# A change to a kernel

A Trainium2 kernel in Tile. Each change is traced through the code before it is run; then its result is given, and at the end why.

## The inputs

From the reference program:

~~~python
kernel_name = 'mk_adaln_d1_jaxref_r8_268de6'
~~~

The reference program's inputs, by name, type and shape:

~~~text
L0_attn_x: float32 [4, 512, 128]
L0_attn_norm_w: float32 [128]
L0_attn_in_w: float32 [512, 128]
L0_attn_in_b: float32 [512]
L0_attn_dwa_k: float32 [256, 1, 4]
L0_attn_dwa_b: float32 [256]
L0_attn_A: float32 [256, 16]
L0_attn_Bm: float32 [16, 256]
L0_attn_sym_k: float32 [256, 1, 9]
L0_attn_sym_b: float32 [256]
L0_attn_pw_w: float32 [256, 256]
L0_attn_pw_b: float32 [256]
L0_attn_ha_w: float32 [128, 256]
L0_attn_ha_b: float32 [128]
L0_attn_hb_w: float32 [128, 256]
L0_attn_hb_b: float32 [128]
L0_attn_fuse_w: float32 [256, 256]
L0_attn_fuse_b: float32 [256]
L0_attn_out_w: float32 [128, 256]
L0_attn_out_b: float32 [128]
L0_ffn_router_w: float32 [160, 128]
L0_ffn_expert_bias: float32 [160]
L0_ffn_w_gate: float32 [160, 64, 128]
L0_ffn_w_down: float32 [160, 128, 64]
L0_ffn_w_gate_shared: float32 [64, 128]
L0_ffn_w_down_shared: float32 [128, 64]
L0_c: float32 [4, 128]
L0_wmod: float32 [128, 768]
~~~

## The kernel

This version passes the check below.

~~~python
from contextlib import ExitStack, nullcontext
import concourse.bass as bass
import concourse.tile as tile
from concourse import mybir
from concourse._compat import with_exitstack
from concourse.bass import ds, ts
from concourse.masks import make_identity
F32 = mybir.dt.float32
BF16 = mybir.dt.bfloat16
I32 = mybir.dt.int32
U32 = mybir.dt.uint32
AF = mybir.ActivationFunctionType
ALU = mybir.AluOpType
AX = mybir.AxisListType
PSUM = bass.MemoryType.PSUM
P = 128
B, L, D = 4, 512, 128
DI, DS, DC = 256, 16, 4
KS = 2 * DC + 1
PAD = KS // 2
E, INTER, TOPK = 160, 64, 8
ROUTED_SCALE = 2.5
BLK = 64
NPAIR = E // 2
NOV = 56
GP = 8
OWN = E * BLK
ROWS = OWN + NOV * P
NGO = NPAIR // GP
NCH, ECH = 4, E // 4
JCH = ECH // 2
NT = L // P
MARK = 2.0**23
VECS = {}
MATS = {}
def _columns(table, widths):
    at = 0
    for name, n in widths:
        table[name] = slice(at, at + n)
        at += n
    return at
NVEC = _columns(
    VECS,
    [
        ("cT", B), ("norm_w", 1), ("in_b", 4), ("dwa_k", 2 * DC), ("dwa_b", 2), ("sym_k", 2 * KS),
        ("sym_b", 2), ("pw_b", 2), ("ha_b", 1), ("hb_b", 1), ("fuse_b", 2),
    ],
)
NMAT = _columns(
    MATS,
    [
        ("out_wT", 2 * D), ("router_wT", E), ("w_gsT", INTER), ("A", 2 * DS), ("BmT", 2 * DS),
        ("in_wT", 2 * DI), ("pw_w", 2 * DI), ("ha_wT", DI), ("hb_wT", DI),
        ("fuse_wT", 2 * DI),
    ],
)
NKEEP = MATS["BmT"].stop
@with_exitstack
def adaln_block(
    ctx: ExitStack, tc: tile.TileContext, x_rows, vecs, wmod, mats, lines, w_gd, w_dsT, w_ov, out_rows
):
    nc = tc.nc
    const = ctx.enter_context(tc.tile_pool(name="const", bufs=1))
    work = ctx.enter_context(tc.tile_pool(name="work", bufs=2))
    moe = ctx.enter_context(tc.tile_pool(name="moe", bufs=2))
    ps_m = [ctx.enter_context(tc.tile_pool(name=f"ps_m{i}", bufs=2, space=PSUM)) for i in range(2)]
    ps_x = ctx.enter_context(tc.tile_pool(name="ps_x", bufs=2, space=PSUM))
    ps_y = ctx.enter_context(tc.tile_pool(name="ps_y", bufs=2, space=PSUM))
    dram = ctx.enter_context(tc.tile_pool(name="dram", bufs=1, space=bass.MemoryType.DRAM))
    def rows_of(t, b):
        return t[ds(b * L, L), :].rearrange("(t p) f -> p t f", t=NT)
    def bank(i, name):
        return ps_m[i % 2].tile([P, 512], F32, tag="a", name=name)
    def tiles(ap):
        return ap.rearrange("p (t f) -> p t f", t=NT)
    def own(b, shape, dtype, tag, name):
        return work.tile(shape, dtype, tag=f"{tag}{b % 2}", name=f"{name}_{b}", bufs=1)
    def resident(g, shape, name):
        return const.tile(shape, F32, tag=f"w{g}", name=name)
    x_sb = [work.tile([P, NT, D], F32, tag="base", name=f"x{b}", bufs=B) for b in range(B)]
    vec = const.tile([P, NVEC], F32, name="vec")
    nc.sync.dma_start(vec, vecs)
    nc.sync.dma_start(x_sb[0], rows_of(x_rows, 0))
    early = resident(NGO - 2, [P, 2 * GP * P], "early")
    zero, silu_t, wmod_sb = early[:, 0 : 4 * D], early[:, ds(4 * D, 4 * D)], early[:, ds(8 * D, 6 * D)]
    nc.scalar.dma_start(wmod_sb, wmod)
    mat0 = resident(NGO - 1, [P, NMAT - NKEEP], "mat0")
    nc.sync.dma_start(mat0, mats[:, ds(NKEEP, NMAT - NKEEP)])
    mat = const.tile([P, NKEEP], F32, name="mat")
    nc.sync.dma_start(mat, mats[:, 0:NKEEP])
    line = own(1, [1, E + D], F32, "low", "line")
    nc.scalar.dma_start(line, lines)
    wds = const.tile([INTER, D], F32, name="wds")
    nc.scalar.dma_start(wds, w_dsT)
    nc.sync.dma_start(x_sb[1], rows_of(x_rows, 1))
    nc.vector.memset(zero, 0.0)
    tables, results = [], []
    for i in range(2):
        t = dram.tile([ROWS, D], F32, tag=f"table{i}", name=f"table{i}")
        tables.append(t)
        t = dram.tile([ROWS, D], F32, tag=f"result{i}", name=f"result{i}")
        results.append(t)
    def clear(i):
        nc.sync.dma_start(
            tables[i].rearrange("(p i r) f -> p i (r f)", p=P, r=4),
            zero.unsqueeze(1).to_broadcast([P, ROWS // P // 4, 4 * D]),
        )
    clear(0)
    for b in range(2, B):
        nc.sync.dma_start(x_sb[b], rows_of(x_rows, b))
    clear(1)
    def v(name, i=0):
        at = VECS[name].start + i
        return vec[:, at : at + 1]
    def m(name):
        at = MATS[name]
        if at.start < NKEEP:
            return mat[:, at]
        return mat0[:, at.start - NKEEP : at.stop - NKEEP]
    ident = const.tile([P, P], F32, name="ident")
    make_identity(nc, ident)
    ones_e = const.tile([P, E], F32, name="ones_e")
    nc.vector.memset(ones_e, 1.0)
    ones = ones_e[0:1, 0:P]
    minus_half = const.tile([P, NT], F32, name="minus_half")
    nc.vector.memset(minus_half, -0.5)
    epsilon = {}
    for eps in (1e-5, 1e-6):
        epsilon[eps] = const.tile([P, 1], F32, tag=f"eps{eps}", name=f"eps{len(epsilon)}")
        nc.vector.memset(epsilon[eps], eps)
    ones16 = const.tile([P, P], BF16, name="ones16")
    nc.vector.memset(ones16, 1.0)
    tri = const.tile([P, P], BF16, name="tri")
    nc.gpsimd.affine_select(
        out=tri, in_=ones16, compare_op=ALU.is_gt, fill=0.0, base=0, pattern=[[1, P]], channel_multiplier=-1
    )
    mark = const.tile([P, P], BF16, name="mark")
    nc.vector.tensor_scalar_mul(mark, ident, MARK)
    i_e = own(1, [P, E], I32, "s", "i_e")
    nc.gpsimd.iota(i_e, pattern=[[1, E]], base=0, channel_multiplier=0)
    i_q = const.tile([P, 1], I32, name="i_q")
    nc.gpsimd.iota(i_q, pattern=[[0, 1]], base=0, channel_multiplier=1)
    key_own = const.tile([P, E], F32, name="key_own")
    nc.vector.tensor_copy(key_own, i_e)
    far = const.tile([P, E], F32, name="far")
    nc.vector.tensor_scalar(far, key_own, -float(BLK), float(OWN - BLK), ALU.mult, ALU.add)
    nc.vector.tensor_scalar_mul(key_own, key_own, 2.0**15 + BLK)
    iota_q = const.tile([P, 1], F32, name="iota_q")
    nc.vector.tensor_copy(iota_q, i_q)
    short = const.tile([1, 2], I32, name="short")
    silu_c = const.tile([P, B], F32, name="silu_c")
    nc.scalar.activation(silu_c, vec[:, VECS["cT"]], AF.Silu)
    silu_t = silu_t.rearrange("p (b c) -> p b c", b=B)
    nc.vector.tensor_copy(silu_t, silu_c.unsqueeze(2).to_broadcast([P, B, P]))
    gb_tok = const.tile([P, B, D], F32, name="gb_tok")
    def away_from_zero(b, g):
        sign = own(b, [P, D], F32, "fm", "sign")
        nc.vector.tensor_scalar(sign, g, 0.0, 2.0, ALU.is_ge, ALU.mult)
        size = own(b, [P, D], F32, "s", "size")
        nc.vector.scalar_tensor_tensor(size, g, -1.0, g, ALU.mult, ALU.max)
        nc.vector.tensor_scalar_max(size, size, 0.25)
        nc.vector.scalar_tensor_tensor(g, sign, -1.0, size, ALU.add, ALU.mult)
    def modulation(b):
        mod = own(b, [P, 5, D], F32, "mod", "mod")
        for i in range(2):
            pm = bank(b, f"pm{b}_{i}")
            nc.tensor.matmul(pm[:, 0 : 3 * D], silu_t[:, b, :], wmod_sb[:, ds(i * 3 * D, 3 * D)], start=True, stop=True)
            n = (3 - i) * D
            nc.scalar.copy(mod[:, ds(3 * i, 3 - i), :].rearrange("p k f -> p (k f)"), pm[:, 0:n])
            if i:
                nc.scalar.copy(gb_tok[:, b, :], pm[:, ds(2 * D, D)])
            nc.vector.tensor_scalar_add(mod[:, 3 * i + 1, :], mod[:, 3 * i + 1, :], 1.0)
            away_from_zero(b, gb_tok[:, b, :] if i else mod[:, 2, :])
        return mod
    def wide(ap):
        return ap.unsqueeze(1).to_broadcast([P, NT, D])
    def inverse_root(early_norm, out, x, scale, eps):
        if early_norm:
            nc.vector.tensor_scalar(out, x, scale, eps, ALU.mult, ALU.add)
            nc.gpsimd.tensor_tensor(out, out, minus_half, ALU.pow)
        else:
            nc.scalar.activation(out, x, AF.Sqrt, bias=epsilon[eps], scale=scale)
            nc.vector.reciprocal(out, out)
    def normed(b, x, name):
        st = own(b, [P, NT, 6], F32, "st", f"st_{name}")
        mv = own(b, [P, NT, 2], F32, "mv", f"mv_{name}")
        with behind(b - 1, "conv") if name == "a" else nullcontext():
            for t in range(NT):
                nc.vector.bn_stats(st[:, t, :], x[:, t, :])
                nc.vector.bn_aggr(mv[:, t, :], st[:, t, :])
        rs = own(b, [P, NT], F32, "rs", f"rs_{name}")
        inverse_root(b == 0 or (b == 1 and name == "a"), rs, mv[:, :, 1], 1.0, 1e-5)
        off = own(b, [P, NT], F32, "off", f"off_{name}")
        nc.vector.scalar_tensor_tensor(off, mv[:, :, 0], -1.0, rs, ALU.mult, ALU.mult)
        u = own(b, [P, NT, D], F32, "u", f"u_{name}")
        for t in range(NT):
            if b == 0 and t % 2 == 0:
                nc.vector.tensor_scalar(
                    u[:, t, :], x[:, t, :], rs[:, t : t + 1], off[:, t : t + 1], ALU.mult, ALU.add
                )
            else:
                nc.scalar.activation(
                    u[:, t, :], x[:, t, :], AF.Identity, bias=off[:, t : t + 1], scale=rs[:, t : t + 1]
                )
        return u
    def keep_warm(n, t):
        pw = ps_x.tile([P, 512], F32, tag="x", name=f"pw_{t.name}")
        for _ in range(n):
            nc.tensor.matmul(pw[:, 0:256], ident, t.rearrange("p t f -> p (t f)")[:, 0:256], start=True, stop=True)
    ready, halves, keep, last = {}, {}, {}, {}
    def behind(b, what):
        return tc.issue_after(last[what, b].ins) if (what, b) in last else nullcontext()
    def behind_first(b, what):
        return behind(0, what) if b == 1 else nullcontext()
    def sequence(b):
        x = x_sb[b]
        with behind(b - 1, "conv"):
            mod = modulation(b)
        u = normed(b, x, "a")
        h = own(b, [P, NT, D], F32, "h", "h")
        nc.vector.tensor_mul(u, u, wide(mod[:, 1, :]))
        last["h", b] = nc.vector.tensor_add(h, u, wide(mod[:, 0, :]))
        if b == 0:
            keep_warm(6, h)
        ssq = own(b, [P, NT], F32, "ssq", "ssq")
        hn = own(b, [P, NT, D], F32, "u", "hn")
        for t in range(NT):
            nc.scalar.activation(hn[:, t, :], h[:, t, :], AF.Square, accum_out=ssq[:, t : t + 1])
        rr = own(b, [P, NT], F32, "rs", "rr")
        inverse_root(b < 2, rr, ssq, 1.0 / D, 1e-6)
        px = bank(b, f"px_h{b}")
        for t in range(NT):
            nc.scalar.activation(hn[:, t, :], h[:, t, :], AF.Copy, scale=rr[:, t : t + 1])
            nc.tensor.transpose(px[:, ts(t, P)], hn[:, t, :], ident)
        hf = own(b, [P, L], F32, "fm", "hf")
        nc.scalar.copy(hf, px)
        yield
        val = own(b, [P, 2, L + 2 * PAD], F32, "val", "val")
        nc.vector.memset(val[:, :, 0:PAD], 0.0)
        nc.vector.memset(val[:, :, PAD + L :], 0.0)
        low = own(b, [P, L], F32, "low", "low")
        nc.vector.memset(low[:, 0:2], 0.0)
        nc.vector.memset(low[:, L - 2 : L], 0.0)
        def spare(pool, tag, name):
            return pool.tile([P, 512], F32, tag=tag, name=name) if b < 2 else bank(b, name)
        def project(ph, o):
            nc.tensor.matmul(ph, in_wn[:, ts(o, P)], hf, start=True, stop=True)
            return ph
        gate = own(b, [P, 2, L], F32, "gate", "gate")
        with behind(b - 1, "out"):
            for c in (1, 0):
                ph = project(bank(b, f"ph{b}_{2 + c}"), 2 + c)
                nc.scalar.activation(val[:, c, PAD : PAD + L], ph, AF.Identity, bias=v("in_b", 2 + c))
        with behind_first(b, "rank"):
            for o in range(2):
                ph = project(spare(ps_x, "x", f"ph{b}_{o}"), o)
                nc.scalar.activation(gate[:, o, :], ph, AF.Sigmoid, bias=v("in_b", o))
        out_bg = own(b, [P, D], F32, "out_bg", "out_bg")
        nc.vector.tensor_mul(out_bg, out_bt, mod[:, 2, :])
        nc.vector.tensor_mul(h, h, wide(mod[:, 2, :]))
        out_wg = own(b, [P, 2, D], F32, "out_wg", "out_wg")
        nc.vector.tensor_mul(out_wg, out_wT, mod[:, 2, :].unsqueeze(1).to_broadcast([P, 2, D]))
        s = own(b, [P, 2, L], F32, "s", "s")
        pu = bank(b, f"pu{b}")
        with behind_first(b, "turned"):
            for c in range(2):
                nc.tensor.matmul(pu, taps[:, c, :], val[:, c, PAD : PAD + L], start=(c == 0), stop=(c == 1))
        for k in range(DC):
            at, to, n = ds(32 * k, 32), max(0, 1 - k), L - abs(k - 1)
            with behind_first(b, "prob"):
                nc.scalar.copy(low[at, to : to + n], pu[at, to + k - 1 : to + k - 1 + n])
        pc = spare(ps_y, "y", f"pc{b}")
        for k in range(KS):
            with behind_first(b, "turned" if k < 3 else "logits0" if k < 5 else "logits1"):
                nc.tensor.matmul(pc, dia[:, k, :], val[:, 0, k : k + L], start=(k == 0), stop=(k == KS - 1))
        with behind_first(b, "h2"):
            nc.vector.tensor_scalar(s[:, 1, :], val[:, 1, 0:L], v("sym_k", KS), v("sym_b", 1), ALU.mult, ALU.add)
        for k in range(1, KS):
            with behind_first(b, "h2" if k < 3 else "slots"):
                last["conv", b] = nc.vector.scalar_tensor_tensor(
                    s[:, 1, :], val[:, 1, k : k + L], v("sym_k", KS + k), s[:, 1, :], ALU.mult, ALU.add
                )
        nc.scalar.activation(s[:, 1, :], s[:, 1, :], AF.Silu)
        last["silu", b] = nc.scalar.activation(s[:, 0, :], pc, AF.Silu, bias=v("sym_b", 0))
        nc.vector.tensor_add(h, h, x)
        nc.vector.tensor_add(h, h, wide(out_bg))
        for o in range(2):
            py = bank(b, f"py{b}_{o}")
            nc.tensor.matmul(py, w_low[:, ts(o, P)], low, start=True, stop=False)
            for c in (1, 0):
                nc.tensor.matmul(py, w_sym[:, c, ts(o, P)], s[:, c, :], start=False, stop=(c == 0))
            nc.vector.scalar_tensor_tensor(
                gate[:, o, :], py, bias_y[:, o : o + 1], gate[:, o, :], ALU.add, ALU.mult
            )
        po = tiles(bank(b, f"po{b}"))
        for t in range(NT):
            for c in range(2):
                last["out", b] = nc.tensor.matmul(
                    po[:, t, :], gate[:, c, ts(t, P)], out_wg[:, c, :], start=(c == 0), stop=(c == 1)
                )
        yield
        x1 = x
        nc.vector.tensor_add(x1, po, h)
        if b == 0:
            keep_warm(6, x1)
        u = normed(b, x1, "f")
        px = bank(b, f"px_g{b}")
        for t in range(NT):
            last["turned", b] = nc.tensor.transpose(px[:, ts(t, P)], u[:, t, :], ident)
        h2f = own(b, [P, L], F32, "fm", "h2f")
        shift, scale = mod_f[:, b : b + 1], mod_f[:, B + b : B + b + 1]
        if b == 0:
            nc.vector.tensor_scalar(h2f[:, 0 : L // 2], px[:, 0 : L // 2], scale, shift, ALU.mult, ALU.add)
            nc.scalar.activation(h2f[:, L // 2 :], px[:, L // 2 :], AF.Identity, bias=shift, scale=scale)
        else:
            nc.scalar.activation(h2f, px, AF.Identity, bias=shift, scale=scale)
        prob = own(b, [P, NT, E], F32, "s", "prob")
        for half in range(2):
            pl = bank(b, f"pl{b}_{half}")
            for i in range(2):
                t = 2 * half + i
                for part in range(3):
                    nc.tensor.matmul(
                        pl[:, ts(i, E)], ones16[0:1, :], bias_r[:, part, :], start=(part == 0), stop=False
                    )
                last[f"logits{half}", b] = nc.tensor.matmul(
                    pl[:, ts(i, E)], h2f[:, ts(t, P)], m("router_wT"), start=False, stop=True
                )
            last["prob", b] = nc.scalar.activation(
                prob[:, ds(2 * half, 2), :], pl[:, 0 : 2 * E].rearrange("p (i e) -> p i e", i=2), AF.Sigmoid
            )
        top = own(b, [P, NT, TOPK], F32, "top", "top")
        repl = own(b, [P, NT, E], F32, "gate", "repl")
        chosen = own(b, [P, NT, E], BF16, "out_wg", "chosen")
        for half in range(2):
            for t in (2 * half, 2 * half + 1):
                nc.vector.max(out=top[:, t, :], in_=prob[:, t, :])
                nc.vector.match_replace(
                    out=repl[:, t, :], in_to_replace=top[:, t, :], in_values=prob[:, t, :], imm_value=-1.0
                )
            at = ds(2 * half, 2)
            nc.vector.tensor_scalar(chosen[:, at, :], repl[:, at, :], 0.0, None, ALU.is_lt)
        h2 = own(b, [P, NT, D], F32, "h2", "h2")
        nc.vector.tensor_mul(u, u, wide(mod[:, 4, :]))
        last["h2", b] = nc.vector.tensor_add(h2, u, wide(mod[:, 3, :]))
        pn = bank(b, f"pn{b}")
        for t in range(NT):
            nc.tensor.matmul(pn[:, 0:E], ones16, chosen[:, t, :], start=(t == 0), stop=(t == NT - 1))
        n = pn[:, 0:E]
        counts = own(b, [P, 3, E], F32, "low", "counts")
        new, cum, away = counts[:, 0, :].bitcast(I32), counts[:, 1, :], counts[:, 2, :]
        if b % 2 == 0:
            nc.vector.tensor_single_scalar(new, n, P - 1.0 - BLK, ALU.add)
        else:
            was = halves[b // 2]
            nc.vector.scalar_tensor_tensor(new, n, P - 1.0 - BLK, was["cap"], ALU.add, ALU.subtract)
        nc.vector.tensor_single_scalar(new, new, 7, ALU.logical_shift_right)
        nc.vector.tensor_tensor_scan(
            cum, ones_e, new, 0.0 if b % 2 == 0 else was["cum"][:, E - 1 : E], ALU.mult, ALU.add
        )
        nc.vector.tensor_sub(away, cum, new)
        if b % 2:
            nc.vector.tensor_sub(away, away, was["new"])
        nc.vector.scalar_tensor_tensor(away, away, float(P), far, ALU.mult, ALU.add)
        if b % 2:
            nc.vector.tensor_sub(away, away, was["moved"])
        key_at = key_own if b % 2 == 0 else was["key"]
        keys = own(b, [P, NT, TOPK], F32, "keys", "keys")
        k2 = own(b, [P, 2, 2, E], F32, "val", "k2")
        for half in range(2):
            pr = spare(ps_y, "y", f"pr{b}_{half}")
            for i in range(2):
                t = 2 * half + i
                for q in range(t + 1):
                    nc.tensor.matmul(
                        pr[:, ts(i, E)], tri if q == t else ones16, chosen[:, q, :],
                        start=(q == 0), stop=False,
                    )
                last["rank", b] = nc.tensor.matmul(pr[:, ts(i, E)], mark, chosen[:, t, :], start=False, stop=True)
            rank = pr[:, 0 : 2 * E].rearrange("p (i e) -> p i e", i=2)
            k1 = k2[:, half, :, :]
            def both(ap):
                return ap.unsqueeze(1).to_broadcast([P, 2, E])
            if b % 2 == 0:
                nc.vector.scalar_tensor_tensor(k1, rank, MARK + BLK, both(away), ALU.is_ge, ALU.mult)
            else:
                nc.vector.scalar_tensor_tensor(k1, rank, -MARK - BLK, both(was["cap"]), ALU.add, ALU.is_ge)
                nc.vector.tensor_mul(k1, k1, both(away))
            nc.vector.tensor_add(k1, k1, rank)
            nc.vector.tensor_add(k1, k1, both(key_at))
            for i in range(2):
                nc.vector.max(out=keys[:, 2 * half + i, :], in_=k1[:, i, :])
        ikey = own(b, [P, NT, TOPK], I32, "ikey", "ikey")
        nc.vector.tensor_copy(ikey, keys)
        slot_in = own(b, [P, NT, TOPK], U32, "slot_in", "slot_in")
        last["slots", b] = nc.vector.tensor_single_scalar(slot_in, ikey.bitcast(U32), 0x7FFF, ALU.bitwise_and)
        for t in range(NT):
            for k in range(TOPK):
                ins = nc.gpsimd.indirect_dma_start(
                    out=tables[b // 2], out_offset=bass.IndirectOffsetOnAxis(ap=slot_in[:, t, k : k + 1], axis=0),
                    in_=h2[:, t, :], in_offset=None, bounds_check=ROWS - 1, oob_is_err=False,
                ).ins
                tc.declare_no_dep(ins, group=f"dispatch{b // 2}", reason="different rows")
                tc.add_to_no_dep_group(f"dispatch{b // 2}", ins)
        with behind(b, "slots"):
            if b % 2 == 0:
                newf = own(b, [P, E], F32, "newf", "newf")
                nc.vector.tensor_copy(newf, new)
                moved = own(b, [P, E], F32, "moved", "moved")
                nc.vector.scalar_tensor_tensor(moved, newf, 1.0, away, ALU.is_ge, ALU.mult)
                cap = own(b, [P, E], F32, "cap", "cap")
                nc.vector.scalar_tensor_tensor(cap, newf, float(P), n, ALU.mult, ALU.subtract)
                key1 = own(b, [P, E], F32, "key1", "key1")
                nc.vector.tensor_add(key1, key_own, moved)
                nc.vector.tensor_add(key1, key1, n)
                halves[b // 2] = {"cap": cap, "cum": cum, "new": newf, "moved": moved, "key": key1}
            else:
                junk = own(b, [NOV, E], F32, "val", "junk")
                eo = own(b, [NOV, 2], F32, "eo", "eo")
                for i, c in enumerate((was["cum"], cum)):
                    nc.vector.scalar_tensor_tensor(
                        junk, c[0:NOV, :], iota_q[0:NOV], ones_e[0:NOV, :], ALU.is_le, ALU.mult,
                        accum_out=eo[:, i : i + 1],
                    )
                nc.vector.scalar_tensor_tensor(eo[:, 0:1], eo[:, 0:1], float(E), eo[:, 0:1], ALU.is_lt, ALU.mult)
                nc.vector.tensor_add(eo[:, 0:1], eo[:, 0:1], eo[:, 1:2])
                peo = bank(b, f"peo{b}")
                nc.tensor.matmul(peo[0:1, 0:NOV], eo[:, 0:1], ident[0:NOV, 0:NOV], start=True, stop=True)
                eo_row = work.tile([1, NOV], I32, tag="eo_row", name=f"eo_row{b}", bufs=2)
                nc.vector.tensor_scalar_min(eo_row, peo[0:1, 0:NOV], float(E - 1))
                nc.vector.tensor_single_scalar(
                    short[:, b // 2 : b // 2 + 1], cum[0:1, E - 1 : E], float(NOV), ALU.is_gt
                )
                halves[b // 2]["eo_row"] = eo_row
        yield
        with behind(b + 1, "conv"):
            row = work.tile([P, NT, TOPK], U32, tag="row", name=f"row{b}", bufs=B)
            nc.vector.tensor_scalar_min(row, slot_in, ROWS - 1.0)
            bits = own(b, [P, 3, NT, TOPK], U32, "bits", "bits")
            nc.vector.tensor_scalar(bits[:, 0], row, 7, 7, ALU.logical_shift_right, ALU.bitwise_and)
            nc.vector.tensor_scalar(bits[:, 1], row, 7, 6, ALU.bitwise_and, ALU.logical_shift_left)
            nc.vector.tensor_scalar(bits[:, 2], row, 0x40, 3, ALU.bitwise_and, ALU.logical_shift_left)
            nc.vector.tensor_single_scalar(row, row, 0xFC38, ALU.bitwise_and)
            for i in range(3):
                nc.vector.tensor_tensor(row, row, bits[:, i], ALU.bitwise_or)
            ek = own(b, [P, NT, TOPK], I32, "ek", "ek")
            nc.vector.tensor_scalar(ek, ikey, 15, 0xFF, ALU.logical_shift_right, ALU.bitwise_and)
            idx = own(b, [P, NT, TOPK], U32, "idx", "idx")
            for t in range(NT):
                nc.vector.max_index(out=idx[:, t, :], in_max=top[:, t, :], in_values=prob[:, t, :])
            hit = own(b, [P, NT, TOPK, TOPK], F32, "val", "hit")
            def square(ap, axis):
                return ap.unsqueeze(axis).to_broadcast([P, NT, TOPK, TOPK])
            nc.vector.tensor_tensor(hit, square(ek, 3), square(idx, 2), ALU.is_equal)
            nc.vector.tensor_mul(hit, hit, square(top, 2))
            wk = work.tile([P, NT, TOPK], F32, tag="wk", name=f"wk{b}", bufs=B)
            nc.vector.tensor_reduce(wk, hit, AX.X, ALU.add)
            tot = own(b, [P, NT], F32, "tot", "tot")
            nc.vector.tensor_reduce(tot, top, AX.X, ALU.add)
            nc.vector.tensor_scalar_add(tot, tot, 1e-9)
            nc.vector.reciprocal(tot, tot)
            nc.vector.tensor_scalar_mul(tot, tot, ROUTED_SCALE)
            nc.vector.tensor_mul(wk, wk, tot.unsqueeze(2).to_broadcast([P, NT, TOPK]))
        ph = bank(b, f"phs{b}")
        nc.tensor.matmul(ph[0:INTER, :], m("w_gsT"), h2f, start=True, stop=True)
        hs = own(b, [INTER, L], F32, "u", "hs")
        nc.scalar.activation(hs, ph[0:INTER, :], AF.Silu)
        pt = tiles(bank(b, f"psh{b}"))
        for t in range(NT):
            nc.tensor.matmul(pt[:, t, :], hs[:, ts(t, P)], wds, start=True, stop=True)
        shared = own(b, [P, NT, D], F32, "h", "shared")
        with behind(b + 1, "conv"):
            nc.vector.tensor_mul(shared, pt, wide(gb_tok[:, b, :]))
            nc.vector.tensor_add(x1, x1, shared)
        for name, t in (("h2", h2f), ("prob", prob)):
            kept = dram.tile(list(t.shape), F32, tag=f"{name}_kept{b}", name=f"{name}_kept{b}")
            with behind(b + 1, "silu"):
                nc.scalar.dma_start(kept, t)
            keep[name, b] = kept
        ready[b] = (row, wk, x1)
        yield
    def weights(g):
        w = resident(g, [P, GP, 2, P], f"w_g{g}")
        nc.sync.dma_start(w, w_gd[g, :, :].rearrange("p (j k i) -> p j k i", j=GP, k=2))
        return w
    def experts(s):
        table, result, eo_row = tables[s], results[s], halves[s]["eo_row"]
        def rows(t, g):
            return t[ds(g * GP * P, GP * P), :].rearrange("(p j) f -> p j f", j=GP)
        def turned(g):
            xg = moe.tile([P, GP, D], F32, tag="xg", name=f"xg{s}_{g}")
            nc.sync.dma_start(xg, rows(table, g))
            xs = moe.tile([P, GP, P], F32, tag="xs", name=f"xs{s}_{g}")
            for half in range(2):
                px = tiles(bank(0, f"px{s}_{g}_{half}"))
                for c in range(4):
                    nc.tensor.transpose(px[:, c, :], xg[:, 4 * half + c, :], ident)
                (nc.scalar.copy if s else nc.vector.tensor_copy)(xs[:, ds(4 * half, 4), :], px)
            return xs
        def outputs(g):
            if s and g % 2:
                return [tiles(bank(1, f"py{s}_{g}_{k}")) for k in range(2)]
            return [ps_y.tile([P, 4, D], F32, tag="y", name=f"py{s}_{g}_{k}") for k in range(2)]
        def store_rows(g, at, py):
            yg = moe.tile([P, GP, D], F32, tag="yg", name=f"yg{s}_{g}")
            nc.scalar.copy(at(yg, 0), py[0])
            (nc.scalar.copy if s else nc.vector.tensor_copy)(at(yg, 1), py[1])
            nc.scalar.dma_start(rows(result, g), yg)
        def own_blocks(g):
            w = w_pairs[g]
            xs = turned(g)
            ph = ps_x.tile([P, GP, BLK], F32, tag="x", name=f"ph{s}_{g}")
            for j in range(GP):
                for r in range(2):
                    nc.tensor.matmul(
                        ph[ds((r ^ (j & 1)) * INTER, INTER), j, :], w[:, j, 0, ds(r * INTER, INTER)],
                        xs[:, :, ds(16 * j + 8 * r, 8)], start=True, stop=True,
                    )
            h = moe.tile([P, GP, BLK], F32, tag="ho", name=f"h{s}_{g}")
            nc.scalar.activation(h, ph, AF.Silu)
            py = outputs(g)
            for j in range(GP):
                for r in range(2):
                    at = ds((r ^ (j & 1)) * INTER, INTER)
                    nc.tensor.matmul(
                        py[j & 1][ds(r * BLK, BLK), j // 2, :], h[at, j, :], w[at, j, 1, :], start=True, stop=True
                    )
            store_rows(g, lambda t, k: t[:, k::2, :], py)
        def overflow_blocks(g):
            ow = moe.tile([P, 4, 2, D + INTER], F32, tag="ow", name=f"ow{s}_{g}", bufs=2)
            with tc.manual_schedule(engines={mybir.EngineType.SP}):
                _, es = nc.values_load_multi_w_load_instructions(
                    eo_row[0:1, ts(g, GP)], engines=(mybir.EngineType.SP,), min_val=0, max_val=E - 1,
                    skip_runtime_bounds_check_because="a count of experts, at most E - 1 by a min",
                )
                for q in range(GP):
                    r, c = q // 4, q % 4
                    nc.sync.dma_start(
                        ow[:, c, r, :],
                        w_ov[ds(es[q], 1), :, ds(r * D, D + INTER)].rearrange("e p k -> p (e k)"),
                    )
            g += NGO
            xs = turned(g)
            ph = ps_x.tile([P, 4, P], F32, tag="x", name=f"ph{s}_{g}")
            for c in range(4):
                for r in range(2):
                    nc.tensor.matmul(
                        ph[ds(r * INTER, INTER), c, :], ow[:, c, r, ds((1 - r) * D, INTER)],
                        xs[:, :, ts(4 * r + c, 16)].rearrange("f i (k q) -> f k i q", k=2), start=True, stop=True,
                    )
            h = moe.tile([P, 4, P], F32, tag="ho", name=f"h{s}_{g}")
            nc.scalar.activation(h, ph, AF.Silu)
            py = outputs(g)
            for c in range(4):
                for r in range(2):
                    at = ds(r * INTER, INTER)
                    nc.tensor.matmul(py[r][:, c, :], h[at, c, :], ow[at, c, r, ds(r * INTER, D)], start=True, stop=True)
            store_rows(g, lambda t, r: t[:, ds(4 * r, 4), :], py)
        for g in range(NGO):
            own_blocks(g)
            if g >= NGO - NOV // GP:
                overflow_blocks(g - NGO + NOV // GP)
    def combine(b):
        slot, wk, base = ready[b]
        out_sb = own(b, [P, NT, D], F32, "u" if b < 2 else "h", "out_sb")
        for t in range(NT):
            yk = own(t, [P, TOPK, D], F32, "s" if t < 2 else "gate", f"yk{b}_{t}")
            for k in range(TOPK):
                nc.gpsimd.indirect_dma_start(
                    out=yk[:, k, :], out_offset=None, in_=results[b // 2],
                    in_offset=bass.IndirectOffsetOnAxis(ap=slot[:, t, k : k + 1], axis=0),
                )
            acc = out_sb[:, t, :]
            nc.vector.tensor_scalar_mul(acc, yk[:, 0, :], wk[:, t, 0:1])
            for k in range(1, TOPK):
                nc.vector.scalar_tensor_tensor(acc, yk[:, k, :], wk[:, t, k : k + 1], acc, ALU.mult, ALU.add)
            nc.vector.tensor_mul(acc, acc, gb_tok[:, b, :])
            nc.vector.tensor_add(acc, acc, base[:, t, :])
        return out_sb
    def dense(b):
        h2f = own(0, [P, L], F32, "fm", f"h2_d{b}")
        prob = own(0, [P, NT, E], F32, "val", f"prob_d{b}")
        for name, t in (("h2", h2f), ("prob", prob)):
            nc.sync.dma_start(t, keep[name, b])
        comb = own(1, [P, NT, E], F32, "val", f"comb_d{b}")
        tot = own(0, [P, NT], F32, "tot", f"tot_d{b}")
        for t in range(NT):
            top = own(0, [P, TOPK], F32, "top", f"top_d{b}_{t}")
            nc.vector.max(out=top, in_=prob[:, t, :])
            nc.vector.match_replace(
                out=comb[:, t, :], in_to_replace=top, in_values=prob[:, t, :], imm_value=-1.0
            )
            nc.vector.tensor_reduce(tot[:, t : t + 1], top, AX.X, ALU.add)
        nc.vector.scalar_tensor_tensor(comb, comb, 0.0, prob, ALU.is_lt, ALU.mult)
        nc.vector.tensor_scalar_add(tot, tot, 1e-9)
        nc.vector.reciprocal(tot, tot)
        nc.vector.tensor_scalar_mul(tot, tot, ROUTED_SCALE)
        nc.vector.tensor_mul(comb, comb, tot.unsqueeze(2).to_broadcast([P, NT, E]))
        parts = own(0, [P, NT, NCH, 3, ECH], BF16, "s", f"parts_d{b}")
        comb4 = comb.rearrange("p t (c e) -> p t c e", c=NCH)
        for part in range(3):
            nc.vector.tensor_copy(parts[:, :, :, part, :], comb4)
            if part < 2:
                nc.vector.tensor_sub(comb4, comb4, parts[:, :, :, part, :])
        combT = own(0, [3 * ECH, NCH, L], BF16, "gate", f"combT_d{b}")
        for c in range(NCH):
            pt = ps_m[0].tile([P, L], BF16, tag="a", name=f"pt_d{b}_{c}")
            for t in range(NT):
                nc.tensor.transpose(
                    pt[0 : 3 * ECH, ts(t, P)], parts[:, t, c, :, :].rearrange("p k e -> p (k e)"), ident16
                )
            nc.vector.tensor_copy(combT[:, c, :], pt[0 : 3 * ECH, :])
        acc = ps_x.tile([P, 512], F32, tag="x", name=f"acc_d{b}")
        for j in range(NPAIR):
            w = w_pairs[j // GP]
            ph = bank(1, f"ph_d{b}_{j}")
            for r in range(2):
                at = ds((r ^ (j & 1)) * INTER, INTER)
                nc.tensor.matmul(ph[at, :], w[:, j % GP, 0, ds(r * INTER, INTER)], h2f, start=True, stop=True)
            pb = ps_y.tile([P, 512], F32, tag="y", name=f"pb_d{b}_{j}")
            nc.tensor.matmul(pb, sel[:, j % JCH, :], combT[:, j // JCH, :], start=True, stop=True)
            hs = moe.tile([P, L], F32, tag="xs", name=f"hs_d{b}_{j}")
            nc.scalar.activation(hs, ph, AF.Silu)
            nc.vector.tensor_mul(hs, hs, pb)
            nc.tensor.matmul(acc, w[:, j % GP, 1, :], hs, start=(j == 0), stop=(j == NPAIR - 1))
        res = own(0, [P, L], F32, "u", f"res_d{b}")
        nc.vector.tensor_copy(res, acc)
        pt = tiles(bank(0, f"pr_d{b}"))
        for t in range(NT):
            nc.tensor.transpose(pt[:, t, :], res[:, ts(t, P)], ident)
        out_sb = own(0, [P, NT, D], F32, "h", f"out_d{b}")
        nc.vector.tensor_mul(out_sb, pt, wide(gb_tok[:, b, :]))
        nc.vector.tensor_add(out_sb, out_sb, ready[b][2])
        nc.sync.dma_start(rows_of(out_rows, b), out_sb)
    parts = [sequence(b) for b in range(B)]
    w_pairs = [weights(g) for g in range(NGO - 2)]
    next(parts[0])
    pm = bank(1, "pm_f")
    for i in range(2):
        nc.tensor.matmul(pm[:, ds(i * B, B)], wmod_sb[:, ds((3 + i) * D, D)], silu_c, start=True, stop=True)
    mod_f = const.tile([P, 2 * B], F32, name="mod_f")
    nc.vector.tensor_copy(mod_f, pm[:, 0 : 2 * B])
    nc.vector.tensor_scalar_add(mod_f[:, B:], mod_f[:, B:], 1.0)
    BmT = m("BmT").rearrange("p (c s) -> p c s", c=2)
    A = m("A").rearrange("p (c s) -> p c s", c=2)
    pw_w = m("pw_w").rearrange("p (c d) -> p c d", c=2)
    ha_wT = m("ha_wT").rearrange("p (c f) -> p c f", c=2)
    hb_wT = m("hb_wT").rearrange("p (c f) -> p c f", c=2)
    fuse_wT = m("fuse_wT").rearrange("p (c o) -> p c o", c=2)
    out_wT = m("out_wT").rearrange("p (c o) -> p c o", c=2)
    bias_r = const.tile([1, 3, E], BF16, name="bias_r")
    for part in range(3):
        nc.vector.tensor_copy(bias_r[:, part, :], line[:, 0:E])
        if part < 2:
            nc.vector.tensor_sub(line[:, 0:E], line[:, 0:E], bias_r[:, part, :])
    pf = bank(1, "pf0")
    nc.tensor.matmul(pf[:, 0:D], ones, line[:, E : E + D], start=True, stop=True)
    out_bt = const.tile([P, D], F32, name="out_bt")
    nc.vector.tensor_copy(out_bt, pf[:, 0:D])
    in_wn = const.tile([P, 2 * DI], F32, name="in_wn")
    nc.vector.tensor_scalar_mul(in_wn, m("in_wT"), v("norm_w"))
    taps = const.tile([P, 2, P], F32, name="taps")
    nc.vector.memset(taps, 0.0)
    for c in range(2):
        for k in range(DC):
            nc.vector.tensor_scalar_mul(taps[:, c, ds(32 * k, DS)], A[:, c, :], v("dwa_k", c * DC + k))
    dia = const.tile([P, KS, P], F32, name="dia")
    for k in range(KS):
        nc.vector.tensor_scalar_mul(dia[:, k, :], ident, v("sym_k", k))
    with behind(0, "h"):
        pf = bank(1, "pf")
        for c in range(2):
            nc.tensor.matmul(pf[:, 0:DS], ha_wT[:, c, :], BmT[:, c, :], start=(c == 0), stop=(c == 1))
        g1 = own(1, [P, DC, 32], F32, "h", "g1")
        nc.vector.memset(g1, 0.0)
        nc.vector.tensor_copy(g1[:, :, 0:DS], pf[:, 0:DS].unsqueeze(1).to_broadcast([P, DC, DS]))
        pf = bank(1, "pf2")
        for c in range(2):
            nc.tensor.matmul(pf[:, 0:DI], hb_wT[:, c, :], pw_w[:, c, :], start=(c == 0), stop=(c == 1))
        hpw = own(1, [P, DI], F32, "gate", "hpw")
        nc.vector.tensor_copy(hpw, pf[:, 0:DI])
        pf = bank(1, "pf3")
        for c in range(2):
            nc.tensor.matmul(pf[:, 0:1], hb_wT[:, c, :], v("pw_b", c), start=(c == 0), stop=(c == 1))
        bias_b = const.tile([P, 1], F32, name="bias_b")
        nc.vector.tensor_add(bias_b, pf[:, 0:1], v("hb_b"))
        pf = bank(1, "pf4")
        nc.tensor.matmul(pf[:, 0:DI], g1.rearrange("p k s -> p (k s)"), fuse_wT[:, 0, :], start=True, stop=True)
        w_low = const.tile([P, DI], F32, name="w_low")
        nc.vector.tensor_copy(w_low, pf[:, 0:DI])
        w_sym = const.tile([P, 2, DI], F32, name="w_sym")
        for c in range(2):
            pf = bank(1, f"pf5_{c}")
            nc.tensor.matmul(pf[:, 0:DI], hpw[:, ts(c, P)], fuse_wT[:, 1, :], start=True, stop=True)
            nc.vector.tensor_copy(w_sym[:, c, :], pf[:, 0:DI])
        pf = bank(1, "pf7")
        for c in range(2):
            nc.tensor.matmul(pf[0:DS, 0:1], A[:, c, :], v("dwa_b", c), start=(c == 0), stop=(c == 1))
        bias_l = const.tile([DS, 1], F32, name="bias_l")
        nc.vector.tensor_copy(bias_l, pf[0:DS, 0:1])
        bias_y = const.tile([P, 2], F32, name="bias_y")
        for c in range(2):
            pf = bank(1, f"pf6_{c}")
            nc.tensor.matmul(pf[:, 0:1], fuse_wT[:, 0, ts(c, P)], v("ha_b"), start=True, stop=False)
            nc.tensor.matmul(pf[:, 0:1], w_low[0:DS, ts(c, P)], bias_l, start=False, stop=False)
            nc.tensor.matmul(pf[:, 0:1], fuse_wT[:, 1, ts(c, P)], bias_b, start=False, stop=True)
            nc.vector.tensor_add(bias_y[:, c : c + 1], pf[:, 0:1], v("fuse_b", c))
    for b in range(B):
        if b:
            next(parts[b])
        next(parts[b])
        if b:
            next(parts[b - 1])
        next(parts[b])
    next(parts[B - 1])
    w_pairs += [weights(g) for g in (NGO - 2, NGO - 1)]
    experts(0)
    outs = [combine(b) for b in range(2)]
    experts(1)
    outs += [combine(b) for b in range(2, B)]
    for b in range(B):
        nc.sync.dma_start(rows_of(out_rows, b), outs[b])
    flags = [nc.values_load(short[0:1, s : s + 1], min_val=0, max_val=1) for s in range(2)]
    with tc.If(flags[0] + flags[1] > 0):
        ident16 = own(1, [P, P], BF16, "u", "ident16")
        nc.vector.tensor_copy(ident16, ident)
        sel = moe.tile([3 * ECH, JCH, P], BF16, tag="ow", name="sel", bufs=2)
        nc.gpsimd.memset(sel, 0.0)
        sel4 = sel.rearrange("p (j k) (e r) -> p j k e r", k=2, e=2)
        for part in range(3):
            for odd in range(2):
                at = sel4[:, :, odd, :, :]
                nc.gpsimd.affine_select(
                    out=at, in_=at, compare_op=ALU.not_equal, fill=1.0, base=-part * ECH - 3 * odd,
                    pattern=[[-4, JCH // 2], [1 if odd else -1, 2], [0, INTER]], channel_multiplier=1,
                )
        for b in range(B):
            dense(b)
def kernel(**inputs):
    import numpy as np
    import concourse.bacc as bacc
    from concourse.bass_utils import run_bass_kernel_spmd
    a = {k[3:].removeprefix("attn_").removeprefix("ffn_"): np.asarray(v) for k, v in inputs.items()}
    def col(v, n):
        return v.reshape(n, P, -1).transpose(1, 0, 2).reshape(P, -1)
    vec = {
        "cT": a["c"].T, "norm_w": col(a["norm_w"], 1), "in_b": col(a["in_b"], 4),
        "dwa_k": col(a["dwa_k"], 2), "dwa_b": col(a["dwa_b"], 2), "sym_k": col(a["sym_k"], 2),
        "sym_b": col(a["sym_b"], 2), "pw_b": col(a["pw_b"], 2), "ha_b": col(a["ha_b"], 1),
        "hb_b": col(a["hb_b"], 1), "fuse_b": col(a["fuse_b"], 2),
    }
    mats = {
        "in_wT": a["in_w"].T, "A": col(a["A"], 2), "BmT": col(a["Bm"].T, 2), "pw_w": col(a["pw_w"], 2),
        "ha_wT": col(a["ha_w"].T, 2), "hb_wT": col(a["hb_w"].T, 2), "fuse_wT": col(a["fuse_w"].T, 2),
        "out_wT": col(a["out_w"].T, 2), "router_wT": a["router_w"].T, "w_gsT": a["w_gate_shared"].T,
    }
    w_g, w_d = a["w_gate"].transpose(0, 2, 1), a["w_down"].transpose(0, 2, 1)
    w_gd = np.stack([w_g.reshape(NPAIR, 2, D, INTER).transpose(0, 2, 1, 3).reshape(NPAIR, P, P),
                     w_d.reshape(NPAIR, P, D)], axis=2)
    w_gd[1::2, :, 1, :] = w_gd[1::2, :, 1, :].reshape(-1, 2, INTER, D)[:, ::-1].reshape(-1, P, D)
    w_d2 = np.tile(w_d, (1, 2, 1))
    arrays = {
        "x": a["x"].reshape(B * L, D),
        "vecs": np.concatenate([vec[k] for k in VECS], axis=1),
        "wmod": a["wmod"],
        "mats": np.concatenate([mats[k] for k in MATS], axis=1),
        "lines": np.concatenate([a["expert_bias"], a["out_b"]])[None, :],
        "w_gd": w_gd.reshape(NGO, GP, P, 2 * P).transpose(0, 2, 1, 3).reshape(NGO, P, GP * 2 * P),
        "w_dsT": a["w_down_shared"].T,
        "w_ov": np.concatenate([w_d2, w_g, w_d2], axis=2),
    }
    arrays = {f"in_{k}": np.ascontiguousarray(v) for k, v in arrays.items()}
    nc = bacc.Bacc("TRN2", target_bir_lowering=False, num_devices=1)
    args = [
        nc.dram_tensor(k, v.shape, mybir.dt.from_np(v.dtype), kind="ExternalInput").ap()
        for k, v in arrays.items()
    ]
    args.append(nc.dram_tensor("out", (B * L, D), F32, kind="ExternalOutput").ap())
    with tile.TileContext(nc, schedule_with_timeline_sim=True) as tc:
        adaln_block(tc, *args)
    r = run_bass_kernel_spmd(nc, [arrays], core_ids=[0])
    return np.asarray(r.results[0]["out"]).reshape(B, L, D)
~~~

## The check

Each version is built for the chip and then run in the instruction-level simulator with its race detector on. The run must end, and the outputs must be finite and agree with the reference within bounds. A version can fail by a data race, a semaphore race, a deadlock, NaN or inf, wrong values, a read of memory that it has not written, or a refusal by the build. The simulator fills memory that was never written with NaN and refuses most reads of bytes that still belong to an earlier tile. Tile gives a tile its slot at its first write; tiles of one tag take their slots in the order in which the code first writes them, while other ready work may be reordered; a deadlock over slots is found when the kernel is built.

## Change 1, to the kernel above

~~~diff
--- before.py
+++ after.py
@@ -273,10 +273,10 @@
         for k in range(KS):
             with behind_first(b, "turned" if k < 3 else "logits0" if k < 5 else "logits1"):
                 nc.tensor.matmul(pc, dia[:, k, :], val[:, 0, k : k + L], start=(k == 0), stop=(k == KS - 1))
-        with behind_first(b, "h2"):
+        with behind(b - 1, "h2"):
             nc.vector.tensor_scalar(s[:, 1, :], val[:, 1, 0:L], v("sym_k", KS), v("sym_b", 1), ALU.mult, ALU.add)
         for k in range(1, KS):
-            with behind_first(b, "h2" if k < 3 else "slots"):
+            with behind(b - 1, "h2" if k < 3 else "slots"):
                 last["conv", b] = nc.vector.scalar_tensor_tensor(
                     s[:, 1, :], val[:, 1, k : k + L], v("sym_k", KS + k), s[:, 1, :], ALU.mult, ALU.add
                 )
@@ -286,7 +286,8 @@
         nc.vector.tensor_add(h, h, wide(out_bg))
         for o in range(2):
             py = bank(b, f"py{b}_{o}")
-            nc.tensor.matmul(py, w_low[:, ts(o, P)], low, start=True, stop=False)
+            with behind_first(b, "rank"):
+                nc.tensor.matmul(py, w_low[:, ts(o, P)], low, start=True, stop=False)
             for c in (1, 0):
                 nc.tensor.matmul(py, w_sym[:, c, ts(o, P)], s[:, c, :], start=False, stop=(c == 0))
             nc.vector.scalar_tensor_tensor(
@@ -347,8 +348,9 @@
         for t in range(NT):
             nc.tensor.matmul(pn[:, 0:E], ones16, chosen[:, t, :], start=(t == 0), stop=(t == NT - 1))
         n = pn[:, 0:E]
-        counts = own(b, [P, 3, E], F32, "low", "counts")
-        new, cum, away = counts[:, 0, :].bitcast(I32), counts[:, 1, :], counts[:, 2, :]
+        ranks = own(b, [P, 6, E], F32, "val", "ranks")
+        new, away = ranks[:, 4, :].bitcast(I32), ranks[:, 5 - b % 2, :]
+        cum = ranks[:, 5, :] if b % 2 else own(b, [P, E], F32, "cum", "cum")
         if b % 2 == 0:
             nc.vector.tensor_single_scalar(new, n, P - 1.0 - BLK, ALU.add)
         else:
@@ -366,7 +368,7 @@
             nc.vector.tensor_sub(away, away, was["moved"])
         key_at = key_own if b % 2 == 0 else was["key"]
         keys = own(b, [P, NT, TOPK], F32, "keys", "keys")
-        k2 = own(b, [P, 2, 2, E], F32, "val", "k2")
+        k2 = ranks[:, 0:4, :].rearrange("p (h i) e -> p h i e", h=2)
         for half in range(2):
             pr = spare(ps_y, "y", f"pr{b}_{half}")
             for i in range(2):
@@ -436,7 +438,7 @@
         with behind(b + 1, "conv"):
             row = work.tile([P, NT, TOPK], U32, tag="row", name=f"row{b}", bufs=B)
             nc.vector.tensor_scalar_min(row, slot_in, ROWS - 1.0)
-            bits = own(b, [P, 3, NT, TOPK], U32, "bits", "bits")
+            bits = work.tile([P, 3, NT, TOPK], U32, tag="bits", name=f"bits{b}", bufs=1)
             nc.vector.tensor_scalar(bits[:, 0], row, 7, 7, ALU.logical_shift_right, ALU.bitwise_and)
             nc.vector.tensor_scalar(bits[:, 1], row, 7, 6, ALU.bitwise_and, ALU.logical_shift_left)
             nc.vector.tensor_scalar(bits[:, 2], row, 0x40, 3, ALU.bitwise_and, ALU.logical_shift_left)
@@ -462,7 +464,8 @@
             nc.vector.tensor_scalar_mul(tot, tot, ROUTED_SCALE)
             nc.vector.tensor_mul(wk, wk, tot.unsqueeze(2).to_broadcast([P, NT, TOPK]))
         ph = bank(b, f"phs{b}")
-        nc.tensor.matmul(ph[0:INTER, :], m("w_gsT"), h2f, start=True, stop=True)
+        with behind(b, "rank"):
+            nc.tensor.matmul(ph[0:INTER, :], m("w_gsT"), h2f, start=True, stop=True)
         hs = own(b, [INTER, L], F32, "u", "hs")
         nc.scalar.activation(hs, ph[0:INTER, :], AF.Silu)
         pt = tiles(bank(b, f"psh{b}"))
~~~

### Trace

1. The hunks, in order.
- Hunk 1: the Vector conv chain on `s[:, 1, :]` goes from `behind_first(b, ...)` to `behind(b - 1, ...)`, which adds ordering edges for b = 2 and 3.
- Hunk 2: the `w_low` matmul into `py` goes under `behind_first(b, "rank")` (TensorE, b = 1 only).
- Hunk 3: `counts` (tag `low`) is gone. `ranks` is [P, 6, E] in tag `val`. `new` is row 4, and `away` is row 5 for even b and row 4 for odd b. `cum` is a tile of its own, tag `cum0`, for even b, and row 5 of `ranks` for odd b.
- Hunk 4: `k2` becomes rows 0 to 3 of `ranks`.
- Hunk 5: `bits` goes from tags `bits0`/`bits1` to one tag `bits`, bufs=1.
- Hunk 6: the `phs` matmul goes behind `last["rank", b]`.

2. Trace order. `next(parts[0])` runs once ahead of the loop. Trip b = 0 runs stages 2 and 3 of sequence 0. Trip b = 1 runs stages 1 and 2 of sequence 1, stage 4 of 0, then stage 3 of 1. Trip b = 2 runs stages 1 and 2 of 2, stage 4 of 1, then stage 3 of 2. Trip 3 is alike, and stage 4 of 3 comes last.

3. Hunk 1: does every added edge point backwards? For b = 2, `last["h2", 1]` and `last["slots", 1]` are set in stage 3 of sequence 1, in trip 1, before stage 2 of sequence 2 is traced. For b = 3 the same holds with sequence 2. For b = 0 the key is absent, so `nullcontext()` applies. Source and target are both on Vector. Stage 3 of b - 1 needs nothing from the conv of b: its `normed(b, x1, "f")` skips the `behind` branch because the name is "f". No cycle arises from these edges.

4. Hunk 2: for b = 1 `last["rank", 0]` is a TensorE matmul from stage 3 of sequence 0, traced earlier. The `start=True` matmul still comes first in the `py` group, since the later ones write the same bank in program order. Moving it back in time leaves the accumulation intact.

5. Hunk 6: `last["rank", b]` is set in stage 3 of the same b, and stage 4 is later. `h2f` and `m("w_gsT")` are unchanged. The edge points backwards.

6. Hunk 5: `bits` of b and b + 1 share a slot. The readers of `bits{b}` are the three `bitwise_or` ops, all in the same stage 4 and all Vector. The next first write comes a whole trip later. The slot is free by then.

7. Space. `cum0` adds 640 bytes and one `bits` tag of 384 goes, so growth is 256 bytes. The total has to be formed.
- Const: ten resident slots of 8192 = 81920. The rest (vec 192, mat 2176, dia 4608, gb_tok 2048, in_wn 2048, w_sym 2048, taps 1024, w_low 1024, bias_r 960, and the small ones) comes to 20704. Sum 102624.
- Moe: xg, xs and yg 8192 each, ho 4096, ow 12288. Sum 40960.
- Work, per parity: low 2048, s 4096, fm 2048, mod 2560, u 2048, h 2048, val 4160, gate 4096, out_wg 1280, out_bg 512, h2 2048, small tags 1024. That is 27968, twice 55936.
- Work, the rest: base 8192, newf/moved/cap/key1 2560, cum0 640, bits 384, eo 32, eo_row 448, row and wk 1024. Work is 69216.

The total is 212800 against about 208 KiB. It fits with little left.

8. Does `ranks` fit its tag? 6 * 160 * 4 = 3840 bytes, under the 4160 of `val`. `k2` as `ranks[:, 0:4, :].rearrange("p (h i) e -> p h i e", h=2)` is [P, 2, 2, E], the old shape.

9. Even b, by hand for b = 0. `new` is row 4, `away` row 5, `cum` separate. `k1` writes rows 0 to 3 and meets neither. `newf` copies `new`, and `moved` reads `away`, both before stage 4's `hit` takes `val0`. `halves[0]["cum"]` points at tile `cum0`, `newf` is a tile of its own, and neither lies in `ranks`. For b = 2, `cum0` is rewritten in stage 3 of sequence 2, after stage 3 of sequence 1 has read it. In sequences 0 and 2 tag `val0` is first written in the order val, ranks, hit, val, ranks, hit, with no overlap of lifetimes.

10. Odd b: does `away` on top of `new` lose a value? `nc.vector.tensor_sub(away, cum, new)` writes exactly the words it reads, element by element at the same address. The later lines use `was["new"]`, not `new`, and `newf` exists only in the even branch. The values survive the aliasing.

11. Odd b: who still holds tag `val1`? `cum` is `ranks[:, 5, :]`, so every read of `cum` is an access to tile `ranks`. After `slots` the odd branch runs `junk = own(b, [NOV, E], F32, "val", "junk")`. For b = 1 that is tag `val1`, `bufs=1`, the same single slot as `ranks`. The loop is `for i, c in enumerate((was["cum"], cum))`.
- i = 0: `scalar_tensor_tensor(junk, was["cum"][0:NOV], ...)`. This is the first write of `junk`, so it needs the slot, and the slot needs `ranks` released. A release depends on all accessors of the tile.
- i = 1: `scalar_tensor_tensor(junk, cum[0:NOV], ...)` reads row 5 of `ranks` and writes `junk`. It is an accessor of `ranks`, so the release waits for it. It also writes `junk`, so it needs `junk` placed, and it is ordered after i = 0 by the write to the same bytes.
- `short` from `cum[0:1, E - 1 : E]` is one more reader of `ranks`, later still.

12. Could some order escape? Issuing i = 1 first does not help: it too writes `junk` in the slot that `ranks` holds while it reads `ranks`. Both tiles must be live in one instruction, and tag `val1` has one slot. Before the change `cum` lay in `counts`, tag `low1`, and the last access to the old `k2` was the `max` into `keys`, ahead of `junk`; that broke the circle. No hunk touches the `junk` line.

13. Weighing. The ordering edges, the aliasing of `away`, the shared `bits` and the space sum all close. The circle in tag `val1` at stage 3 of sequence 1 is certain on every schedule: `junk` waits for the release of `ranks`, and `ranks` waits for an instruction that writes `junk`. The scheduler should find it while allocating slots, before anything is simulated. The forecast is a deadlock at build.

Verdict before the run: it deadlocks (chance of passing: 3 in 100).

### Result

The version deadlocked.

~~~text
DeadlockException: Deadlock detected!
Tile w_g8_1846 (needed by I-1847, InstDMACopy from kernel.py::487) is waiting for a slot of tag 'w8' of pool 'const' (bufs=1); all of that tag's slots are held by early_85.
Tile junk_1_994 (needed by I-996, InstTensorScalarPtr from kernel.py::423) is waiting for a slot of tag 'val1' of pool 'work' (bufs=1); all of that tag's slots are held by ranks_1_857.
Tile pr2_1_1277 (needed by I-1278, InstMatmult from kernel.py::377) is waiting for a slot of tag 'a' of pool 'ps_m0' (bufs=2); all of that tag's slots are held by pn2_1253, pr2_0_1266.
Tile cum_2_1259 (needed by I-1262, InstTensorScalarPtr from kernel.py::360) is waiting for a slot of tag 'cum0' of pool 'work' (bufs=1); all of that tag's slots are held by cum_0_462.
Tile xg0_2_1962 (needed by I-1963, InstDMACopy from kernel.py::495) is waiting for a slot of tag 'xg' of pool 'moe' (bufs=2); all of that tag's slots are held by xg0_0_1850, xg0_1_1906.
If the tiles on a line above must be live at the same time, raise bufs= for their tag or give some of them another tag.
  line 782, in kernel: with tile.TileContext(nc, schedule_with_timeline_sim=True) as tc:
~~~

## Trying a fix

Steps 11 and 12 found it: I-996 needs junk_1_994, which waits in tag 'val1' (bufs=1) for ranks_1_857, still read through cum. The cum_2_1259 line follows: cum_0_462 awaits that instruction. Junk needs another free slot; 'low1', left by counts, costs no bytes.

~~~diff
--- before.py
+++ after.py
@@ -418,5 +418,5 @@
                 halves[b // 2] = {"cap": cap, "cum": cum, "new": newf, "moved": moved, "key": key1}
             else:
-                junk = own(b, [NOV, E], F32, "val", "junk")
+                junk = own(b, [NOV, E], F32, "low", "junk")
                 eo = own(b, [NOV, 2], F32, "eo", "eo")
                 for i, c in enumerate((was["cum"], cum)):
~~~

Low of the same b is last read by the py matmuls, ahead of stage 3, so junk can take 'low1' while ranks stays live; low of b = 3 comes after junk of b = 1. Junk's 640 bytes fit in the 2048 of that tag, so the total stays 212800 of about 208 KiB. The remaining risk is a fault the deadlock hid, in the new ordering edges. Both counts close. Chance of passing: 91 in 100.

The patched version passed the check.

The run confirms that the slot circle is gone and that no other fault stops this version in the check; the patched version was not run on a chip. The patch cures the fault for the check. It gives up part of the early release of `low1`: `low` of b = 3 now waits for `junk` of b = 1. Tag `gate1`, free once `chosen` has read `repl`, would also hold `junk` by its size; that was not tried.

## Why change 1 failed

The rule comes from the code's `bufs=1` and from the message: two tiles of one tag that must live together need two slots, and one instruction that writes the one and reads the other makes them live together.

Before the change `cum` lay in `counts`, under `low`, so `junk` could take `val1` as soon as the last `max` had read `k2`. The message's remaining lines are likely waits downstream of the one over `val1`.

On a chip. The build stops while the instructions are being ordered, so no program exists and nothing reaches a chip.

The trace in hindsight. The forecast of a deadlock at build was right. Steps 11 and 12 decided it. Step 6's "a whole trip later" does not hold for b = 3: stage 4 of 3 follows stage 4 of 2 with only stage 3 of 3 traced between them. The shared `bits` tag is still sound, because the reads of `bits2` need nothing from `bits3` and Tile makes its first write wait for them. Step 7's sum recounts to the same total, and the patch leaves it unchanged. The message settles the pair and that the build stops over slots. The patched version passes with all six hunks of the change in place, so the added edges, the single `bits` tag and the in-place `away` together are accepted by this check; no run tested one of them alone.

To carry over. When a value such as `cum` is moved into a tile of another tag with `bufs=1`, list every later first write under that tag and check that no remaining read of the moved value is in an instruction that writes the new tile or depends on its first write. A read that is free of both can be issued ahead of that first write, even where the code has it later.
